# Attention phase, GpSimd layer-norm step: an extra small add into a new one-column SBUF tensor ahead of each normalising instruction

A Trainium2 kernel in raw Bass, reviewed for correctness before it was run.

## The reference

~~~python
import numpy as np
import jax
import jax.numpy as jnp
def _softmax(x, axis=-1):
    return jax.nn.softmax(x, axis=axis)
def _gelu(x):
    return jax.nn.gelu(x, approximate=True)
def _silu(x):
    return jax.nn.silu(x)
def _sigmoid(x):
    return jax.nn.sigmoid(x)
def _layernorm(x, axis=-1, eps=1e-05):
    m = jnp.mean(x, axis=axis, keepdims=True)
    v = jnp.var(x, axis=axis, keepdims=True)
    return (x - m) / jnp.sqrt(v + eps)
def _scatter_add(tgt, idx, src, axis=0):
    return tgt.at[idx].add(src)
def _segment_sum(src, seg, n):
    return jax.ops.segment_sum(src, seg, n)
kernel_name = 'mk_seq_preln_d1_jaxref_r4_605610'
def setup_inputs(seed: int=0):
    np.random.seed(seed)
    _w = jnp.asarray
    def _L0_attn_setup():
        import jax, jax.numpy as jnp
        import numpy as np
        HID, H, KV, D = (512, 16, 4, 128)
        ROPE_THETA = 10000.0
        GATE_NORM = 16.0
        def _rope_cos_sin(n, d, dtype=jnp.float32):
            inv_freq = 1.0 / ROPE_THETA ** (jnp.arange(0, d, 2, dtype=jnp.float32) / d)
            freqs = jnp.arange(n, dtype=jnp.float32)[:, None] * inv_freq[None, :]
            cos = jnp.cos(freqs).astype(dtype)[None, :, None, :]
            sin = jnp.sin(freqs).astype(dtype)[None, :, None, :]
            return (cos, sin)
        def _apply_rotary(x, cos, sin):
            x1, x2 = jnp.split(x, 2, axis=-1)
            return jnp.concatenate([x1 * cos - x2 * sin, x2 * cos + x1 * sin], axis=-1)
        def _forward(hidden_states, Wq, Wk, Wv, Wo):
            b, n, _ = hidden_states.shape
            groups = H // KV
            q = hidden_states @ Wq
            k = hidden_states @ Wk
            v = hidden_states @ Wv
            g = k
            q = q.reshape(b, n, H, D)
            k = k.reshape(b, n, KV, D)
            v = v.reshape(b, n, KV, D)
            g = g.reshape(b, n, KV, D)
            k = jnp.repeat(k, groups, axis=2)
            v = jnp.repeat(v, groups, axis=2)
            g = jnp.repeat(g, groups, axis=2)
            sq, sk, sv = (q, k, v)
            qs = jax.nn.softmax(q.astype(jnp.float32), axis=-1)
            ks = jax.nn.softmax(k.astype(jnp.float32), axis=-1)
            gl = jax.nn.log_sigmoid(g.astype(jnp.float32)) / GATE_NORM
            cos, sin = _rope_cos_sin(n, D)
            sq = _apply_rotary(sq, cos, sin)
            sk = _apply_rotary(sk, cos, sin)
            def step(S, inp):
                q_t, k_t, v_t, g_t = inp
                S = S * jnp.exp(g_t)[..., None] + k_t[..., None] * v_t[..., None, :]
                o_t = jnp.einsum('bhk,bhkv->bhv', q_t, S)
                return (S, o_t)
            xs = tuple((jnp.moveaxis(a, 1, 0) for a in (qs, ks, v, gl)))
            S0 = jnp.zeros((b, H, D, D), dtype=jnp.float32)
            _, o_gla = jax.lax.scan(step, S0, xs)
            o_gla = jnp.moveaxis(o_gla, 0, 1)
            scale = D ** (-0.5)
            scores = jnp.einsum('bqhd,bkhd->bhqk', sq, sk) * scale
            causal = jnp.tril(jnp.ones((n, n), dtype=bool))
            scores = jnp.where(causal[None, None], scores, jnp.finfo(scores.dtype).min)
            attn = jax.nn.softmax(scores, axis=-1)
            y = jnp.einsum('bhqk,bkhd->bqhd', attn, sv)
            o = 0.5 * y + 0.5 * o_gla
            o = o.reshape(b, n, H * D).astype(hidden_states.dtype)
            return o @ Wo
        key = jax.random.key(seed)
        k1, k2, k3, k4, k5 = jax.random.split(key, 5)
        s = 0.02
        return {'hidden_states': jax.random.normal(k1, (1, 512, HID), dtype=jnp.float32), 'Wq': jax.random.normal(k2, (HID, H * D), dtype=jnp.float32) * s, 'Wk': jax.random.normal(k3, (HID, KV * D), dtype=jnp.float32) * s, 'Wv': jax.random.normal(k4, (HID, KV * D), dtype=jnp.float32) * s, 'Wo': jax.random.normal(k5, (H * D, HID), dtype=jnp.float32) * s}
    _L0_attn_in = _L0_attn_setup()
    def _L0_ffn_setup():
        import math
        import jax, jax.numpy as jnp
        import numpy as np
        from jax import lax
        D = 512
        I = 256
        E = 32
        K = 4
        NG = 8
        TKG = 3
        NSH = 2
        SCALE = 2.5
        CF = 1.25
        B, S = (2, 512)
        def _router(x, router_w, e_bias):
            scores = jax.nn.sigmoid(x @ router_w.T)
            sc = scores + e_bias[None, :]
            T = x.shape[0]
            gs = sc.reshape(T, NG, E // NG)
            group_scores = lax.top_k(gs, 2)[0].sum(-1)
            _, gidx = lax.top_k(group_scores, TKG)
            gmask = jnp.zeros((T, NG), sc.dtype).at[jnp.arange(T)[:, None], gidx].set(1.0)
            smask = jnp.repeat(gmask, E // NG, axis=1)
            masked = jnp.where(smask > 0, sc, 0.0)
            _, topk_idx = lax.top_k(masked, K)
            topk_w = jnp.take_along_axis(scores, topk_idx, axis=1)
            topk_w = topk_w / (topk_w.sum(-1, keepdims=True) + 1e-20)
            topk_w = topk_w * SCALE
            return (topk_idx.astype(jnp.int32), topk_w)
        def _moe_forward(hidden_states, router_w, e_bias, W_gate, W_up, W_down, shared_gate, shared_up, shared_down):
            b, s, d = hidden_states.shape
            T = b * s
            C = int(math.ceil(CF * T / E))
            EC = E * C
            x = hidden_states.reshape(T, d)
            topk_idx, topk_w = _router(x, router_w, e_bias)
            expert_flat = topk_idx.reshape(-1)
            w_flat = topk_w.reshape(-1)
            tok_flat = jnp.repeat(jnp.arange(T, dtype=jnp.int32), K)
            sort_ix = jnp.argsort(expert_flat)
            e_sorted = expert_flat[sort_ix]
            tok_s = tok_flat[sort_ix]
            w_s = w_flat[sort_ix]
            counts = jnp.zeros(E, jnp.int32).at[e_sorted].add(1)
            group_start = jnp.concatenate([jnp.zeros(1, jnp.int32), jnp.cumsum(counts)[:-1].astype(jnp.int32)])
            pos = jnp.arange(T * K, dtype=jnp.int32) - group_start[e_sorted]
            valid = pos < C
            dest = e_sorted * C + jnp.where(valid, pos, 0)
            slots_token = jnp.zeros(EC, jnp.int32).at[dest].add(jnp.where(valid, tok_s, 0))
            slots_w = jnp.zeros(EC, w_s.dtype).at[dest].add(jnp.where(valid, w_s, 0.0))
            Xp = x[slots_token].reshape(E, C, d)
            G = jnp.einsum('ecd,edi->eci', Xp, W_gate)
            U = jnp.einsum('ecd,edi->eci', Xp, W_up)
            Y = jnp.einsum('eci,eid->ecd', jax.nn.silu(G) * U, W_down)
            Yf = Y.reshape(EC, d) * slots_w[:, None]
            out = jnp.zeros((T, d), x.dtype).at[slots_token].add(Yf)
            shared = jax.nn.silu(x @ shared_gate.T) * (x @ shared_up.T) @ shared_down.T
            return (out + shared).reshape(b, s, d)
        key = jax.random.key(seed)
        ks = jax.random.split(key, 8)
        def rn(k, shape, scale=0.02):
            return jax.random.normal(k, shape, jnp.float32) * scale
        return {'hidden_states': jax.random.normal(ks[0], (B, S, D), jnp.float32), 'router_w': rn(ks[1], (E, D)), 'e_bias': jnp.zeros((E,), jnp.float32), 'W_gate': rn(ks[2], (E, D, I)), 'W_up': rn(ks[3], (E, D, I)), 'W_down': rn(ks[4], (E, I, D)), 'shared_gate': rn(ks[5], (I * NSH, D)), 'shared_up': rn(ks[6], (I * NSH, D)), 'shared_down': rn(ks[7], (D, I * NSH))}
    _L0_ffn_in = _L0_ffn_setup()
    _d = {'L0_attn_hidden_states': _L0_attn_in['hidden_states'], 'L0_attn_Wq': _L0_attn_in['Wq'], 'L0_attn_Wk': _L0_attn_in['Wk'], 'L0_attn_Wv': _L0_attn_in['Wv'], 'L0_attn_Wo': _L0_attn_in['Wo'], 'L0_ffn_router_w': _L0_ffn_in['router_w'], 'L0_ffn_e_bias': _L0_ffn_in['e_bias'], 'L0_ffn_W_gate': _L0_ffn_in['W_gate'], 'L0_ffn_W_up': _L0_ffn_in['W_up'], 'L0_ffn_W_down': _L0_ffn_in['W_down'], 'L0_ffn_shared_gate': _L0_ffn_in['shared_gate'], 'L0_ffn_shared_up': _L0_ffn_in['shared_up'], 'L0_ffn_shared_down': _L0_ffn_in['shared_down']}
    _x0 = _d['L0_attn_hidden_states']
    _d['L0_attn_hidden_states'] = jax.random.normal(jax.random.fold_in(jax.random.key(seed), 1), (8, 512, 512), dtype=_x0.dtype)
    del _x0
    return _d
def reference(L0_attn_hidden_states, L0_attn_Wq, L0_attn_Wk, L0_attn_Wv, L0_attn_Wo, L0_ffn_router_w, L0_ffn_e_bias, L0_ffn_W_gate, L0_ffn_W_up, L0_ffn_W_down, L0_ffn_shared_gate, L0_ffn_shared_up, L0_ffn_shared_down):
    def _L0_attn_ref(hidden_states, Wq, Wk, Wv, Wo):
        import jax, jax.numpy as jnp
        import numpy as np
        HID, H, KV, D = (512, 16, 4, 128)
        ROPE_THETA = 10000.0
        GATE_NORM = 16.0
        def _rope_cos_sin(n, d, dtype=jnp.float32):
            inv_freq = 1.0 / ROPE_THETA ** (jnp.arange(0, d, 2, dtype=jnp.float32) / d)
            freqs = jnp.arange(n, dtype=jnp.float32)[:, None] * inv_freq[None, :]
            cos = jnp.cos(freqs).astype(dtype)[None, :, None, :]
            sin = jnp.sin(freqs).astype(dtype)[None, :, None, :]
            return (cos, sin)
        def _apply_rotary(x, cos, sin):
            x1, x2 = jnp.split(x, 2, axis=-1)
            return jnp.concatenate([x1 * cos - x2 * sin, x2 * cos + x1 * sin], axis=-1)
        def _forward(hidden_states, Wq, Wk, Wv, Wo):
            b, n, _ = hidden_states.shape
            groups = H // KV
            q = hidden_states @ Wq
            k = hidden_states @ Wk
            v = hidden_states @ Wv
            g = k
            q = q.reshape(b, n, H, D)
            k = k.reshape(b, n, KV, D)
            v = v.reshape(b, n, KV, D)
            g = g.reshape(b, n, KV, D)
            k = jnp.repeat(k, groups, axis=2)
            v = jnp.repeat(v, groups, axis=2)
            g = jnp.repeat(g, groups, axis=2)
            sq, sk, sv = (q, k, v)
            qs = jax.nn.softmax(q.astype(jnp.float32), axis=-1)
            ks = jax.nn.softmax(k.astype(jnp.float32), axis=-1)
            gl = jax.nn.log_sigmoid(g.astype(jnp.float32)) / GATE_NORM
            cos, sin = _rope_cos_sin(n, D)
            sq = _apply_rotary(sq, cos, sin)
            sk = _apply_rotary(sk, cos, sin)
            def step(S, inp):
                q_t, k_t, v_t, g_t = inp
                S = S * jnp.exp(g_t)[..., None] + k_t[..., None] * v_t[..., None, :]
                o_t = jnp.einsum('bhk,bhkv->bhv', q_t, S)
                return (S, o_t)
            xs = tuple((jnp.moveaxis(a, 1, 0) for a in (qs, ks, v, gl)))
            S0 = jnp.zeros((b, H, D, D), dtype=jnp.float32)
            _, o_gla = jax.lax.scan(step, S0, xs)
            o_gla = jnp.moveaxis(o_gla, 0, 1)
            scale = D ** (-0.5)
            scores = jnp.einsum('bqhd,bkhd->bhqk', sq, sk) * scale
            causal = jnp.tril(jnp.ones((n, n), dtype=bool))
            scores = jnp.where(causal[None, None], scores, jnp.finfo(scores.dtype).min)
            attn = jax.nn.softmax(scores, axis=-1)
            y = jnp.einsum('bhqk,bkhd->bqhd', attn, sv)
            o = 0.5 * y + 0.5 * o_gla
            o = o.reshape(b, n, H * D).astype(hidden_states.dtype)
            return o @ Wo
        return _forward(hidden_states, Wq, Wk, Wv, Wo)
    def _L0_ffn_ref(hidden_states, router_w, e_bias, W_gate, W_up, W_down, shared_gate, shared_up, shared_down):
        import math
        import jax, jax.numpy as jnp
        import numpy as np
        from jax import lax
        D = 512
        I = 256
        E = 32
        K = 4
        NG = 8
        TKG = 3
        NSH = 2
        SCALE = 2.5
        CF = 1.25
        B, S = (2, 512)
        def _router(x, router_w, e_bias):
            scores = jax.nn.sigmoid(x @ router_w.T)
            sc = scores + e_bias[None, :]
            T = x.shape[0]
            gs = sc.reshape(T, NG, E // NG)
            group_scores = lax.top_k(gs, 2)[0].sum(-1)
            _, gidx = lax.top_k(group_scores, TKG)
            gmask = jnp.zeros((T, NG), sc.dtype).at[jnp.arange(T)[:, None], gidx].set(1.0)
            smask = jnp.repeat(gmask, E // NG, axis=1)
            masked = jnp.where(smask > 0, sc, 0.0)
            _, topk_idx = lax.top_k(masked, K)
            topk_w = jnp.take_along_axis(scores, topk_idx, axis=1)
            topk_w = topk_w / (topk_w.sum(-1, keepdims=True) + 1e-20)
            topk_w = topk_w * SCALE
            return (topk_idx.astype(jnp.int32), topk_w)
        def _moe_forward(hidden_states, router_w, e_bias, W_gate, W_up, W_down, shared_gate, shared_up, shared_down):
            b, s, d = hidden_states.shape
            T = b * s
            C = int(math.ceil(CF * T / E))
            EC = E * C
            x = hidden_states.reshape(T, d)
            topk_idx, topk_w = _router(x, router_w, e_bias)
            expert_flat = topk_idx.reshape(-1)
            w_flat = topk_w.reshape(-1)
            tok_flat = jnp.repeat(jnp.arange(T, dtype=jnp.int32), K)
            sort_ix = jnp.argsort(expert_flat)
            e_sorted = expert_flat[sort_ix]
            tok_s = tok_flat[sort_ix]
            w_s = w_flat[sort_ix]
            counts = jnp.zeros(E, jnp.int32).at[e_sorted].add(1)
            group_start = jnp.concatenate([jnp.zeros(1, jnp.int32), jnp.cumsum(counts)[:-1].astype(jnp.int32)])
            pos = jnp.arange(T * K, dtype=jnp.int32) - group_start[e_sorted]
            valid = pos < C
            dest = e_sorted * C + jnp.where(valid, pos, 0)
            slots_token = jnp.zeros(EC, jnp.int32).at[dest].add(jnp.where(valid, tok_s, 0))
            slots_w = jnp.zeros(EC, w_s.dtype).at[dest].add(jnp.where(valid, w_s, 0.0))
            Xp = x[slots_token].reshape(E, C, d)
            G = jnp.einsum('ecd,edi->eci', Xp, W_gate)
            U = jnp.einsum('ecd,edi->eci', Xp, W_up)
            Y = jnp.einsum('eci,eid->ecd', jax.nn.silu(G) * U, W_down)
            Yf = Y.reshape(EC, d) * slots_w[:, None]
            out = jnp.zeros((T, d), x.dtype).at[slots_token].add(Yf)
            shared = jax.nn.silu(x @ shared_gate.T) * (x @ shared_up.T) @ shared_down.T
            return (out + shared).reshape(b, s, d)
        return _moe_forward(hidden_states, router_w, e_bias, W_gate, W_up, W_down, shared_gate, shared_up, shared_down)
    x = L0_attn_hidden_states
    x = x + _L0_attn_ref(_layernorm(x, axis=-1), L0_attn_Wq, L0_attn_Wk, L0_attn_Wv, L0_attn_Wo)
    x = x + _L0_ffn_ref(_layernorm(x, axis=-1), L0_ffn_router_w, L0_ffn_e_bias, L0_ffn_W_gate, L0_ffn_W_up, L0_ffn_W_down, L0_ffn_shared_gate, L0_ffn_shared_up, L0_ffn_shared_down)
    return x
_drawn_inputs = setup_inputs
def setup_inputs(seed=0):
    import zlib
    import numpy as np
    out = dict(_drawn_inputs(seed))
    spreads = {'L0_ffn_e_bias': (0.0, 0.324)}
    factors = {'L0_attn_Wq': 8.0,
     'L0_attn_Wk': 8.0,
     'L0_ffn_router_w': 2.976,
     'L0_ffn_W_gate': 2.787,
     'L0_ffn_W_up': 2.735,
     'L0_ffn_W_down': 2.732}
    for name, (base, spread) in spreads.items():
        noise = np.random.default_rng([zlib.crc32(name.encode()), seed]).standard_normal(out[name].shape)
        drawn = base * np.exp(spread * noise) if base else spread * noise
        out[name] = jnp.asarray(drawn.astype(out[name].dtype))
    for name, factor in factors.items():
        out[name] = (out[name] * factor).astype(out[name].dtype)
    return out
~~~

## The kernel before

This version passed the check below.

Parts that the change does not touch are left out, as marked.

~~~python
from contextlib import ExitStack
import concourse.bass as bass
import numpy as np
from concourse import mybir
P = 128
F32 = mybir.dt.float32
BF16 = mybir.dt.bfloat16
FP16 = mybir.dt.float16
I32 = mybir.dt.int32
U32 = mybir.dt.uint32
ALU = mybir.AluOpType
ACT = mybir.ActivationFunctionType
AX_X = mybir.AxisListType.X
DM = 512
DC = DM // P
HEADS = 16
KV = 4
G = HEADS // KV
DH = 128
HALF = DH // 2
SEQ = 512
NT = SEQ // P
SUB = 32
NSUB = P // SUB
EPS = 1e-5
GATE_NORM = 16.0
ROPE_THETA = 10000.0
HUGE = 3.0e38
NEG = -1.0e30
THREE = ((0, 0), (0, 1), (1, 0))
X_SCALE = 2.0 ** 10
W_SCALE = 2.0 ** 10
O_SCALE = 2.0 ** 8
def attention_phase(nc, x, w_q, w_k, w_v, w_o, consts, x2):
    B = x.shape[0]
    QK = (G + 1) * DH
    with ExitStack() as ctx:
        def sb(name, shape, dt=F32):
            return ctx.enter_context(nc.sbuf_tensor(name, shape, dt))
        def sem(name):
            return ctx.enter_context(nc.semaphore(name))
        wq = [sb(f"wq_{n}", [P, DC, HEADS * DH], FP16) for n in ("high", "low")]
        wkv = [sb(f"wkv_{n}", [P, DC, KV, 2 * DH], FP16) for n in ("high", "low")]
        wo = [sb(f"wo_{n}", [P, HEADS, DM], FP16) for n in ("high", "low")]
        rope = sb("rope", [P, NT, 2, HALF])
        ident = sb("ident", [P, P])
        upto = sb("upto", [P, P])
        beyond = sb("beyond", [P, P])
        keep = sb("keep", [P, P])
        ident_b = sb("ident_b", [P, P], BF16)
        future_b = sb("future_b", [P, P], BF16)
        qr_t = [sb(f"qr_t{n}", [P, G, SEQ]) for n in range(2)]
        kr_t = [sb(f"kr_t{n}", [P, SEQ]) for n in range(2)]
        val = [sb(f"val{n}", [P, NT, DH]) for n in range(2)]
        q_in = [sb(f"q_in{n}", [P, G, SEQ - P]) for n in range(2)]
        local = [sb(f"local{n}", [P, NT, G, P]) for n in range(2)]
        state = [sb(f"state{n}", [P, NT - 1, DH]) for n in range(2)]
        o_t = [sb(f"o_t_{n}", [P, G, SEQ], FP16) for n in ("high", "low")]
        x_in = sb("x_in", [P, NT, DM])
        x_acc = sb("x_acc", [P, NT, DM])
        x_t = [sb(f"x_t_{n}", [P, DC, SEQ], FP16) for n in ("high", "low")]
        parts = sb("parts", [P, 2, QK])
        qk = sb("qk", [P, QK])
        rot = sb("rot", [P, QK])
        soft = sb("soft", [P, QK])
        neg_top = sb("neg_top", [P, G + 1])
        tot = sb("tot", [P, G + 1])
        inv_tot = sb("inv_tot", [P, G + 1])
        logs = sb("logs", [P, DH])
        gate = sb("gate", [P, DH])
        decay = sb("decay", [P, (NSUB + 1) * P])
        keys = sb("keys", [P, 2 * P])
        span = sb("span", [P, 2 * P])
        k_dec = sb("k_dec", [P, NSUB, P])
        q_dec = sb("q_dec", [P, G, P])
        k_rest = sb("k_rest", [P, DH])
        prob = sb("prob", [P, 2, SEQ])
        prob_t = sb("prob_t", [P, NT, SEQ])
        neg_max = sb("neg_max", [P, G * NT])
        row_sum = sb("row_sum", [P, G * NT])
        inv_sum = sb("inv_sum", [P, G * NT])
        bn = sb("bn", [P, NT, 6])
        mv = sb("mv", [P, NT, 2])
        vpe = sb("vpe", [P, NT])
        rstd = sb("rstd", [P, NT])
        newton = sb("newton", [P, NT])
        qkv_ps = ctx.enter_context(nc.psum_tensor("qkv_ps", [P, 2 * 512], F32))
        tr_ps = [ctx.enter_context(nc.psum_tensor(f"tr_ps{n}", [P, 512], F32)) for n in range(2)]
        score_ps = [ctx.enter_context(nc.psum_tensor(f"score_ps{n}", [P, 512], F32)) for n in range(2)]
        out_ps = ctx.enter_context(nc.psum_tensor("out_ps", [P, 512], F32))
        prob_ps = [out_ps, ctx.enter_context(nc.psum_tensor("prob_ps", [P, 512], F32))]
        loaded = sem("constants_loaded")
        stage_loaded = [sem(f"stage_loaded{n}") for n in range(DC + 2)]
        w_high = sem("w_high")
        w_low = sem("w_low")
        masks_cast = sem("masks_cast")
        x_loaded = sem("x_loaded")
        x2_stored = sem("x2_stored")
        acc_loaded = sem("acc_loaded")
        stats_step = sem("stats_step")
        root_step = sem("root_step")
        newton_step = sem("newton_step")
        xn_ready = sem("xn_ready")
        xn_turned = sem("xn_turned")
        x_high_ready = sem("x_high_ready")
        x_t_ready = sem("x_t_ready")
        q_done = sem("q_done")
        kv_done = sem("kv_done")
        tops_ready = sem("tops_ready")
        cosines_ready = sem("cosines_ready")
        sines_ready = sem("sines_ready")
        logs_step = sem("logs_step")
        gate_ready = sem("gate_ready")
        qk_ready = sem("qk_ready")
        val_ready = sem("val_ready")
        exps_ready = sem("exps_ready")
        inv_ready = sem("inv_ready")
        rot_ready = sem("rot_ready")
        soft_ready = sem("soft_ready")
        keys_turned = sem("keys_turned")
        kr_t_ready = sem("kr_t_ready")
        keys_copied = sem("keys_copied")
        span_ready = sem("span_ready")
        diffs_ready = sem("diffs_ready")
        decay_ready = sem("decay_ready")
        queries_turned = sem("queries_turned")
        qr_t_ready = sem("qr_t_ready")
        soft_turned = sem("soft_turned")
# ... lines 129 to 149 left out
        PROJECTION = (0, 1, 3, 2)
        ALL_LOADS = 16 * 5
# ... lines 152 to 155 left out
        STAGES = len(stage)
# ... lines 157 to 180 left out
        def _(sp):
            sp.dma_start(x_in[:], x[0].rearrange("(i p) d -> p i d", p=P)).then_inc(x_loaded, 16)
            sp.dma_start(rope[:], consts["rope"].rearrange("(i p) a d -> p i a d", p=P)).then_inc(loaded, 16)
            for to, name in ((ident, "ident"), (upto, "upto"), (beyond, "beyond"), (keep, "keep")):
                sp.dma_start(to[:], consts[name]).then_inc(loaded, 16)
            for n in range(DC):
# ... lines 187 to 197 left out
                sp.dma_start(x_in[:], x[b].rearrange("(i p) d -> p i d", p=P)).then_inc(x_loaded, 16)
            def store(b):
                for n in range(2):
                    sp.wait_ge(x2_added[n], KV * (NT // 2) * (b + 1))
                sp.dma_start(x2[b].rearrange("(i p) d -> p i d", p=P), x_acc[:]).then_inc(x2_stored, 16)
            def next_acc(b):
                sp.wait_ge(x2_stored, 16 * b)
                sp.dma_start(x_acc[:], x[b].rearrange("(i p) d -> p i d", p=P)).then_inc(acc_loaded, 16)
            if B > 1:
                next_in(1)
            if B > 2:
                with sp.Fori(0, B - 2) as b:
                    next_in(b + 2)
                    store(b)
                    next_acc(b + 1)
            if B > 1:
                store(B - 2)
                next_acc(B - 1)
            store(B - 1)
            sp.wait_ge(x2_stored, 16 * B)
        @block.gpsimd
        def _(pool):
            pool.wait_ge(loaded, ALL_LOADS)
            def rope_sines(a, i):
                pool.wait_ge(qk_ready, a + 1)
                pool.wait_ge(rot_ready, a)
                nc.gpsimd.tensor_tensor(parts[:, 1, :].rearrange("p (h d) -> p h d", d=HALF),
                                        qk[:].rearrange("p (h d) -> p h d", d=HALF),
                                        rope[:, i, 1:2, :].to_broadcast([P, 2 * (G + 1), HALF]), ALU.mult).then_inc(sines_ready, 1)
            def rotate(a):
                pool.wait_ge(cosines_ready, a + 1)
                pool.wait_ge(sines_ready, a + 1)
                pool.wait_ge(keys_turned, a)
                pool.wait_ge(queries_turned, a)
                xc = parts[:, 0, :].rearrange("p (h s d) -> p h s d", s=2, d=HALF)
                xs = parts[:, 1, :].rearrange("p (h s d) -> p h s d", s=2, d=HALF)
                r = rot[:].rearrange("p (h s d) -> p h s d", s=2, d=HALF)
                nc.gpsimd.tensor_tensor(r[:, :, 0, :], xc[:, :, 0, :], xs[:, :, 1, :], ALU.subtract)
                nc.gpsimd.tensor_tensor(r[:, :, 1, :], xc[:, :, 1, :], xs[:, :, 0, :], ALU.add).then_inc(rot_ready, 1)
            def differences(a):
                pool.wait_ge(keys_copied, a + 1)
                pool.wait_ge(q_dec_ready, a)
                pool.wait_ge(k_dec_ready, a)
                run = keys[:, P:2 * P]
                runs = run.rearrange("p (c s) -> p c s", s=SUB)
                mid = runs[:, :, SUB // 2 - 1:SUB // 2]
                nc.gpsimd.tensor_tensor(decay[:, 0:NSUB * P].rearrange("p (c s) -> p c s", s=P),
                                        mid.to_broadcast([P, NSUB, P]),
                                        run.unsqueeze(1).to_broadcast([P, NSUB, P]), ALU.subtract)
                nc.gpsimd.tensor_tensor(decay[:, NSUB * P:(NSUB + 1) * P].rearrange("p (c s) -> p c s", s=SUB),
                                        runs, mid.to_broadcast([P, NSUB, SUB]), ALU.subtract).then_inc(diffs_ready, 1)
            def decayed_keys(a):
                pool.wait_ge(decay_ready, a + 1)
                pool.wait_ge(local_done, a)
                nc.gpsimd.tensor_tensor(k_dec[:], decay[:, 0:NSUB * P].rearrange("p (c s) -> p c s", s=P),
                                        keys[:, 0:P].unsqueeze(1).to_broadcast([P, NSUB, P]), ALU.mult).then_inc(k_dec_ready, 1)
            def key_rest(ua, i):
                a, n = NT * ua + i, (NT - 1) * ua + i
                pool.wait_ge(span_ready, a + 1)
                pool.wait_ge(update_done, n)
                pool.wait_ge(soft_ready, a + 1)
                nc.gpsimd.tensor_tensor(k_rest[:], span[:, P:2 * P], soft[:, G * DH:QK], ALU.mult).then_inc(k_rest_ready, 1)
            def norm(b, i):
                pool.wait_ge(newton_step, 8 * b + 8)
                pool.wait_ge(x_loaded, 16 * (b + 1))
                nc.gpsimd.tensor_scalar(x_in[:, i, :], x_in[:, i, :], mv[:, i, 0:1], rstd[:, i:i + 1],
                                        ALU.subtract, ALU.mult).then_inc(xn_ready, 1)
            def head():
                for i in range(NT):
                    norm(0, i)
            def unit(c, b, g, prepare, more):
                ua, p = (0, 0) if c is None else (c + 1, (g + 1) % 2)
                if prepare and c is not None:
                    pool.wait_ge(attended, G * c)
                for s in range(NT):
                    if more and g == KV - 2:
                        norm(b + 1, s)
                    if prepare and s:
                        differences(NT * ua + s - 1)
                        key_rest(ua, s - 1)
                        decayed_keys(NT * ua + s - 1)
                    if prepare:
                        rope_sines(NT * ua + s, s)
                        rotate(NT * ua + s)
                if prepare:
                    differences(NT * ua + NT - 1)
                    decayed_keys(NT * ua + NT - 1)
            each_sequence(pool, head, unit)
        @block.scalar
        def _(act):
            act.preload_act_table_set("natural_log_exp_and_others")
            def split_high(n):
                if n < STAGES:
                    act.wait_ge(stage_loaded[n], 16)
                else:
                    act.wait_ge(stage_loaded[n - STAGES + 1], 32)
                whole, (high, low) = weight_parts(n)
                nc.scalar.activation(high, whole, ACT.Copy, scale=W_SCALE).then_inc(w_high, 1)
            def root(b):
                act.wait_ge(stats_step, (2 * NT + 1) * (b + 1))
                nc.scalar.activation(rstd[:], vpe[:], ACT.Ln).then_inc(root_step, 1)
                act.wait_ge(root_step, 2 * b + 1)
                nc.scalar.activation(rstd[:], rstd[:], ACT.Exp, scale=-0.5).then_inc(root_step, 1)
            def turned_x(b, i, bank):
                act.wait_ge(xn_turned, NT * b + i + 1)
                nc.scalar.activation(x_t[0][:, :, i * P:(i + 1) * P], bank[:].rearrange("p (c t) -> p c t", c=DC),
                                     ACT.Copy, scale=X_SCALE).then_inc(x_high_ready, 1)
            def head():
                root(0)
                for i in range(NT):
                    turned_x(0, i, tr_ps[i % 2])
                for n in range(STAGES):
                    split_high(n)
                act.wait_ge(w_low, STAGES)
            def exponent(c, h, i):
                n, k, j, w = block_index(c, h, i), use_index(c, h, i), NT * h + i, P * (i + 1)
                act.wait_ge(max_ready, n + 1)
                act.wait_ge(prob_turned[i % 2], k)
                nc.scalar.activation(prob[:, i % 2, 0:w], score_ps[i % 2][:, 0:w], ACT.Exp, bias=neg_max[:, j:j + 1],
                                     accum_out=row_sum[:, j:j + 1]).then_inc(exp_ready[i % 2], 1)
            def past(c, h, i):
                act.wait_ge(diag_ready, block_index(c, h, i) + 1)
                act.wait_ge(attended, G * c + h)
                nc.scalar.copy(prob_t[:, 0:i, i * P:(i + 1) * P],
                               prob_ps[i % 2][:, 0:i * P].rearrange("p (j t) -> p j t", t=P)).then_inc(past_copied, 1)
            def out_copy(c, h):
                act.wait_ge(attended, G * c + h + 1)
                act.wait_ge(projected, NT * c)
                nc.scalar.activation(o_t[0][:, h, :], out_ps[:], ACT.Copy, scale=O_SCALE).then_inc(o_high_ready, 1)
            def take_products(a, p, i):
                act.wait_ge(q_done, a + 1)
# ... lines 329 to 403 left out
        def _(dve):
            dve.wait_ge(loaded, ALL_LOADS)
            nc.vector.tensor_copy(ident_b[:], ident[:]).then_inc(masks_cast, 1)
            nc.vector.tensor_scalar(future_b[:], beyond[:], NEG * GATE_NORM, None, ALU.mult).then_inc(masks_cast, 1)
            def split_low(n):
# ... lines 409 to 415 left out
            def variances(b):
# ... lines 417 to 421 left out
                dve.wait_ge(stats_step, (2 * NT + 1) * b + 2 * NT)
                nc.vector.tensor_scalar(vpe[:], mv[:, :, 1], EPS, None, ALU.add).then_inc(stats_step, 1)
            def refine(b):
                dve.wait_ge(root_step, 2 * b + 2)
                dve.wait_ge(stats_step, (2 * NT + 1) * (b + 1))
                for r in range(2):
# ... lines 428 to 433 left out
                    dve.wait_ge(newton_step, n + 2)
                    nc.vector.tensor_scalar(newton[:], newton[:], -0.5, 1.5, ALU.mult, ALU.add).then_inc(newton_step, 1)
                    dve.wait_ge(newton_step, n + 3)
                    nc.vector.tensor_tensor(rstd[:], rstd[:], newton[:], ALU.mult).then_inc(newton_step, 1)
# ... lines 438 to 464 left out
            def diagonal(c, h, i, p):
# ... lines 466 to 468 left out
                nc.vector.tensor_tensor(prob_t[:, i, i * P:(i + 1) * P], prob_ps[i % 2][:, i * P:(i + 1) * P],
                                        local[p][:, i, h, :], ALU.add).then_inc(diag_ready, 1)
            def feature_max(a):
                dve.wait_ge(qk_ready, a + 1)
# ... lines 473 to 496 left out
            def apply_decays(a, ua, i, p):
# ... lines 498 to 507 left out
                if i < NT - 1:
                    n = (NT - 1) * ua + i
                    dve.wait_ge(update_done, n + 1)
                    if i:
                        dve.wait_ge(state_ready, n)
                        nc.vector.scalar_tensor_tensor(out=state[p][:, i, :], in0=state[p][:, i - 1, :],
                                                       scalar=span[:, P - 1:P],
                                                       in1=tr_ps[1][:, 0:DH], op0=ALU.mult, op1=ALU.add).then_inc(state_ready, 1)
                    else:
                        nc.vector.tensor_copy(state[p][:, 0, :], tr_ps[1][:, 0:DH]).then_inc(state_ready, 1)
# ... lines 518 to 526 left out
            def residual(c, b, g, tiles, bank=None):
                for i in tiles:
# ... lines 529 to 533 left out
                    nc.vector.scalar_tensor_tensor(out=x_acc[:, i, :], in0=(bank or score_ps[i % 2])[:],
                                                   scalar=0.5 / (O_SCALE * W_SCALE), in1=x_acc[:, i, :], op0=ALU.mult,
                                                   op1=ALU.add).then_inc(x2_added[i % 2], 1)
            def unit(c, b, g, prepare, more):
                ua, p = (0, 0) if c is None else (c + 1, (g + 1) % 2)
# ... lines 539 to 604 left out
        def _(pe):
            pe.wait_ge(loaded, ALL_LOADS)
            pe.wait_ge(masks_cast, 2)
            def turn_x(b, i, bank):
                pe.wait_ge(xn_ready, NT * b + i + 1)
                for d in range(DC):
                    ins = nc.tensor.transpose(bank[:, d * P:(d + 1) * P], x_in[:, i, d * P:(d + 1) * P], ident[:])
                ins.then_inc(xn_turned, 1)
            def turn_next_x(c, b, i):
# ... lines 614 to 636 left out
            def turn_probs(c, h, i):
# ... lines 638 to 643 left out
                for j in range(i + 1):
                    ins = nc.tensor.transpose(prob_ps[i % 2][:, j * P:(j + 1) * P], prob[:, i % 2, j * P:(j + 1) * P], ident[:])
                ins.then_inc(prob_turned[i % 2], 1)
            def attend(c, h, p):
# ... lines 648 to 700 left out
            def turn_features(a):
# ... lines 702 to 704 left out
                pe.wait_ge(local_ready, a)
                nc.tensor.transpose(tr_ps[0][:, 0:P], rot[:, G * DH:QK], ident[:])
                nc.tensor.transpose(tr_ps[0][:, P:2 * P], soft[:, G * DH:QK], ident[:])
                nc.tensor.matmul(tr_ps[0][:, 2 * P:3 * P], gate[:], upto[:], start=True, stop=True)
                nc.tensor.matmul(tr_ps[0][:, 3 * P:4 * P], beyond[:], gate[:], start=True, stop=True).then_inc(keys_turned, 1)
            def turn_queries(a, ua, i, c, b, g, more):
# ... lines 711 to 716 left out
                for h in range(G):
                    ins = nc.tensor.transpose(tr_ps[1][:, h * P:(h + 1) * P], rot[:, h * P:(h + 1) * P], ident[:])
                ins.then_inc(queries_turned, 1)
            def linear(a, ua, i, p):
                pe.wait_ge(keys_copied, a + 1)
                pe.wait_ge(kr_t_ready, a + 1)
                for h in range(G):
                    ins = nc.tensor.transpose(tr_ps[0][:, h * P:(h + 1) * P], soft[:, h * P:(h + 1) * P], ident[:])
                ins.then_inc(soft_turned, 1)
                if i < NT - 1:
# ... lines 727 to 806 left out
E_ = 32
GROUPS = 8
TOP_GROUPS = 3
K = 4
FF = 256
FC = FF // P
SH = 512
SC = SH // P
ROUTE_SCALE = 2.5
FAR = 1.0e6
PICKED = -1.0e30
H_SCALE = 2.0 ** 6
# ... lines 819 to 824 left out
def routing_phase(nc, x2, router_w, e_bias, shared_gate, shared_up, shared_down, consts, y, base_dram, pairs_dram):
    B = x2.shape[0]
    T = B * SEQ
    cap = capacity(T)
    ROUTE_STEPS = 55
    n_ct, ct = slot_tiles(cap)
    GE = E_ // GROUPS
    with ExitStack() as ctx:
        def sb(name, shape, dt=F32):
            return ctx.enter_context(nc.sbuf_tensor("r_" + name, shape, dt))
        def sem(name):
            return ctx.enter_context(nc.semaphore("r_" + name))
        ident = sb("ident", [P, P])
        before = sb("before", [P, P])
        before_b = sb("before_b", [P, P], BF16)
# ... lines 840 to 887 left out
        pair_now = sb("pair_now", [P, NT, K, 2])
        spare = sb("spare", [P, 2])
        sk_i = sb("sk_i", [P, NT, K], I32)
        wsum = sb("wsum", [P, NT])
        tr_ps = [ctx.enter_context(nc.psum_tensor(f"r_tr_ps{n}", [P, 512], F32)) for n in range(2)]
        gate_ps = [ctx.enter_context(nc.psum_tensor(f"r_gate_ps{n}", [P, 512], F32)) for n in range(2)]
        up_ps = [ctx.enter_context(nc.psum_tensor(f"r_up_ps{n}", [P, 512], F32)) for n in range(2)]
        down_ps = gate_ps
        lg_ps = ctx.enter_context(nc.psum_tensor("r_lg_ps", [P, NT, E_], F32))
        pos_ps = ctx.enter_context(nc.psum_tensor("r_pos_ps", [P, NT, E_], F32))
# ... lines 898 to 936 left out
        ALL_LOADS = 16 * 9
# ... lines 938 to 946 left out
        def _(sp):
            sp.dma_start(xb[:], x2[0].rearrange("(i p) d -> p i d", p=P)).then_inc(x_loaded, 16)
            sp.dma_start(no_pair[:], consts["no_pair"]).then_inc(loaded, 16)
            for to, name in ((ident, "ident"), (before, "before")):
                sp.dma_start(to[:], consts[name]).then_inc(loaded, 16)
            sp.dma_start(rw[:], router_w).then_inc(loaded, 16)
# ... lines 953 to 977 left out
            sp.wait_ge(spare_rows_cleared, 16)
        @block.gpsimd
        def _(pool):
            pool.wait_ge(loaded, ALL_LOADS)
            pool.wait_ge(table_cleared, 16)
            pool.wait_ge(cast, 4)
            def y_low(b):
                for i in range(NT):
                    t = slice(i * P, (i + 1) * P)
                    pool.wait_ge(up_done, SC * b)
                    pool.wait_ge(y_high_ready, NT * b + i + 1)
                    nc.gpsimd.tensor_tensor(y_part[1][:, :, t], y_t[:, :, t], y_part[0][:, :, t], ALU.subtract).then_inc(y_low_ready, 1)
            def sequence(b, last):
                for f in range(SC):
                    pool.wait_ge(down_done, NT * b)
                    pool.wait_ge(h_high_ready, SC * b + f + 1)
                    nc.gpsimd.tensor_tensor(h_part[1][:, f, :], h[:, f, :], h_part[0][:, f, :], ALU.subtract).then_inc(h_low_ready, 1)
                if not last:
                    y_low(b + 1)
                pool.wait_ge(loaded, ALL_LOADS)
                pool.wait_ge(scattered, 16 * NT * K * b)
                nc.gpsimd.tensor_copy(pair_now[:, :, :, 0], token[:, bass.ts(b, NT), :]).then_inc(token_copied, 1)
                pool.wait_ge(token_copied, b + 1)
                pool.wait_ge(slots_ready, b + 1)
                nc.gpsimd.tensor_tensor(spare[:, 1:2], spare[:, 0:1], spare[:, 0:1], ALU.add)
                for i in range(NT):
                    for k in range(K):
# ... lines 1005 to 1066 left out
        def _(pe):
            pe.wait_ge(loaded, ALL_LOADS)
            pe.wait_ge(cast, 3)
            for d in range(DC):
                ins = nc.tensor.transpose(tr_ps[0][:, d * E_:(d + 1) * E_], rw[:, d * P:(d + 1) * P], ident[0:E_, 0:E_])
            ins.then_inc(rw_turned, 1)
            pe.wait_ge(rw_ready, 1)
            pe.wait_ge(shared_loaded, 16 * 3)
            for n in range(3):
                for q in range(4):
# ... lines 1077 to 1079 left out
                    for d in range(4):
                        ins = nc.tensor.transpose(gate_ps[m % 2][:, d * P:(d + 1) * P], raw[n][:, q, d * P:(d + 1) * P], ident[:])
                    ins.then_inc(w_turned, 1)
            pe.wait_ge(w_ready, 12)
            def turn(b):
                for i in range(NT):
                    pe.wait_ge(yn_ready, NT * b + i + 1)
                    pe.wait_ge(y_high_ready, NT * b + (i - 1 if i >= 2 else 0))
                    for d in range(DC):
                        ins = nc.tensor.transpose(tr_ps[i % 2][:, d * P:(d + 1) * P], yn[:, i, d * P:(d + 1) * P], ident[:])
                    ins.then_inc(yn_turned, 1)
            def logits(b):
# ... lines 1092 to 1137 left out
        def _(dve):
# ... lines 1139 to 1142 left out
            nc.vector.memset(zeros[:], 0.0).then_inc(zeros_ready, 1)
            nc.vector.memset(spare[:], 0.0).then_inc(cast, 1)
            dve.wait_ge(cast, 3)
            def statistics(b):
# ... lines 1147 to 1154 left out
                dve.wait_ge(stats_step, base + 2 * NT)
                nc.vector.tensor_scalar(vpe[:], mv[:, :, 1], EPS, None, ALU.add).then_inc(stats_step, 1)
            def normalise(b):
                dve.wait_ge(root_step, 2 * b + 2)
                dve.wait_ge(stats_step, (2 * NT + 1) * (b + 1))
                for r in range(2):
# ... lines 1161 to 1165 left out
                    dve.wait_ge(newton_step, n + 2)
                    nc.vector.tensor_scalar(newton[:], newton[:], -0.5, 1.5, ALU.mult, ALU.add).then_inc(newton_step, 1)
                    dve.wait_ge(newton_step, n + 3)
                    nc.vector.tensor_tensor(rstd[:], rstd[:], newton[:], ALU.mult).then_inc(newton_step, 1)
# ... lines 1170 to 1187 left out
            def group_scores(b):
                nonlocal now, steps
                now, steps = b, 0
                dve.wait_ge(score_ready, b + 1)
                step(tt(biased[:], score[:], over_tiles(bias[:]), ALU.add))
                pairs = biased[:].rearrange("p i (g q r) -> p (i g) q r", q=GE // 2, r=2)
                step(tt(hi[:], pairs[:, :, :, 0], pairs[:, :, :, 1], ALU.max))
# ... lines 1195 to 1199 left out
                step(tt(g2[:], g2[:], g3[:], ALU.max))
                step(tt(gsf, gsf, g2[:], ALU.add))
            def best_groups(b):
                for i in range(NT):
# ... lines 1204 to 1212 left out
                step(ins)
                step(tt(beats[:], beats[:], ties[:], ALU.add))
                step(nc.vector.tensor_reduce(rank[:], beats[:], AX_X, ALU.add))
                step(nc.vector.tensor_scalar(rank[:], rank[:], float(TOP_GROUPS), None, ALU.is_lt))
                step(tt(v[:].rearrange("p i (g q) -> p (i g) q", q=GE), biased[:].rearrange("p i (g q) -> p (i g) q", q=GE),
                        rank[:].unsqueeze(2).to_broadcast([P, NT * GROUPS, GE]), ALU.mult))
            def picks(ks):
                for k in ks:
# ... lines 1221 to 1225 left out
                    step(nc.vector.scalar_tensor_tensor(out=v[:], in0=hot[:, :, k, :], scalar=PICKED, in1=v[:],
                                                        op0=ALU.mult, op1=ALU.add))
            def count_picks(b):
                dve.wait_ge(places_done, b)
                step(nc.vector.tensor_scalar(cand[:], v[:], 0.5 * PICKED, None, ALU.is_lt))
                for i in range(NT):
                    nc.vector.tensor_copy(seen_b[:, i, :], seen[:])
                    step(tt(seen[:], seen[:], cand[:, i, :], ALU.add))
                nc.vector.tensor_copy(picked[:], cand[:]).then_inc(picks_ready, 1)
            def pick_weights(b):
                dve.wait_ge(scattered, 16 * NT * K * b)
                step(tt(prod[:], hot[:], score[:].unsqueeze(2).to_broadcast([P, NT, K, E_]), ALU.mult))
                step(nc.vector.tensor_reduce(wk[:], prod[:], AX_X, ALU.add))
                step(nc.vector.tensor_reduce(wsum[:], wk[:], AX_X, ALU.add))
                step(nc.vector.tensor_scalar(wsum[:], wsum[:], 1e-20, None, ALU.add))
                step(nc.vector.reciprocal(wsum[:], wsum[:]))
                step(tt(wk[:], wk[:], wsum[:].unsqueeze(2).to_broadcast([P, NT, K]), ALU.mult))
            def pick_slots(b):
                dve.wait_ge(places_done, b + 1)
                step(nc.vector.tensor_scalar(over[:], pos_ps[:], float(cap), FAR, ALU.is_ge, ALU.mult))
                step(tt(slot[:], pos_ps[:], over_tiles(first[:]), ALU.add))
                step(tt(slot[:], slot[:], over[:], ALU.add))
                step(tt(prod[:], hot[:], slot[:].unsqueeze(2).to_broadcast([P, NT, K, E_]), ALU.mult))
                step(nc.vector.tensor_reduce(sk[:], prod[:], AX_X, ALU.add))
                step(nc.vector.tensor_scalar(pair_now[:, :, :, 1], wk[:], ROUTE_SCALE / (H_SCALE * W_SCALE), None, ALU.mult))
                nc.vector.tensor_copy(sk_i[:], sk[:]).then_inc(slots_ready, 1)
# ... lines 1252 to 1261 left out
            def residual(b, i):
                dve.wait_ge(xr_loaded, 16 * (b + 1))
                dve.wait_ge(down_done, NT * b + i + 1)
                nc.vector.scalar_tensor_tensor(out=xr[:, i, :], in0=down_ps[i % 2][:], scalar=1.0 / (O_SCALE * W_SCALE),
                                               in1=xr[:, i, :], op0=ALU.mult, op1=ALU.add).then_inc(summed, 1)
            def head(b):
                statistics(b)
# ... lines 1269 to 1298 left out
def expert_phase(nc, y, w_gate, w_up, w_down, consts, pairs_dram, acc_dram, out):
    T = y.shape[0] * SEQ
    cap = capacity(T)
    n_ct, ct = slot_tiles(cap)
    UNROLL = 4
    ROUNDS = E_ // UNROLL
    yf = y.rearrange("b t d -> (b t) d")
    out_rows = out.rearrange("b t d -> (b t) d")
    with ExitStack() as ctx:
        def sb(name, shape, dt=F32):
            return ctx.enter_context(nc.sbuf_tensor("e_" + name, shape, dt))
        def sem(name):
            return ctx.enter_context(nc.semaphore("e_" + name))
        def sems(name, n):
            return [sem(f"{name}{i}") for i in range(n)]
        def banks(name):
            return [ctx.enter_context(nc.psum_tensor(f"e_{name}{n}", [P, 512], F32)) for n in range(2)]
        ident = sb("ident", [P, P])
        spare = sb("spare", [P, 1 + 2 * UNROLL])
        who = sb("who", [E_, cap, 2])
        who_i = sb("who_i", [ct, n_ct, E_], I32)
# ... lines 1320 to 1376 left out
        def _(sp):
            sp.dma_start(who[:].rearrange("e c o -> e (c o)"), pairs_dram.rearrange("(e c) o -> e (c o)", e=E_)).then_inc(loaded, 16)
            sp.dma_start(ident[:], consts["ident"]).then_inc(loaded, 16)
            def load(r, n, first):
                e = UNROLL * r + n
# ... lines 1382 to 1398 left out
            sp.wait_ge(copied_out, 32)
        @block.gpsimd
        def _(pool):
            for n in range(UNROLL):
                for j in range(n_ct):
                    nc.gpsimd.memset(xg[n][j][:], 0.0)
            nc.gpsimd.memset(spare[:], 0.0).then_inc(cleared, 1)
            pool.wait_ge(cleared, 1)
            pool.wait_ge(who_ready, 1)
            def gather(r, n, first):
                pool.wait_ge(gathered[n], 16 * n_ct * r)
                pool.wait_ge(who_ready, 1)
                nc.gpsimd.tensor_copy(now[n][:], who_i[:, :, bass.ds(UNROLL * r + n, 1)].rearrange("p j e -> p (j e)")).then_inc(now_ready, 1)
                pool.wait_ge(now_ready, UNROLL * r + n + 1)
                if not first:
                    pool.wait_ge(turned, n_ct * (UNROLL * (r - 1) + n + 1))
                nc.gpsimd.tensor_tensor(spare[:, 1 + n:2 + n], spare[:, 0:1], spare[:, 0:1], ALU.add)
                for j in range(n_ct):
                    pool.indirect_dma_start(xg[n][j][:], None, yf, bass.IndirectOffsetOnAxis(ap=now[n][:, j:j + 1], axis=0),
                                            bounds_check=T - 1, oob_is_err=False).then_inc(gathered[n], 16)
            def add(r, n, first):
                e = UNROLL * r + n
                pool.wait_ge(yo_ready, n_ct * (e + 1))
                nc.gpsimd.tensor_copy(goal[n][:], who_i[:, :, bass.ds(e, 1)].rearrange("p j e -> p (j e)")).then_inc(goal_ready, 1)
                pool.wait_ge(goal_ready, e + 1)
                if n:
                    pool.wait_ge(added[n - 1], 16 * n_ct * (r + 1))
                elif not first:
                    pool.wait_ge(added[UNROLL - 1], 16 * n_ct * r)
                nc.gpsimd.tensor_tensor(spare[:, 1 + UNROLL + n:2 + UNROLL + n], spare[:, 0:1], spare[:, 0:1], ALU.add)
                for j in range(n_ct):
                    pool.indirect_dma_start(acc_dram, bass.IndirectOffsetOnAxis(ap=goal[n][:, j:j + 1], axis=0), yo[n][:, j, :], None,
                                            bounds_check=T + cap - 1, oob_is_err=True, compute_op=ALU.add).then_inc(added[n], 16)
            for n in range(UNROLL):
                gather(0, n, True)
            for n in range(UNROLL):
                gather(1, n, False)
                add(0, n, True)
            with pool.Fori(2, ROUNDS) as r:
                for n in range(UNROLL):
                    gather(r, n, False)
                    add(r - 1, n, False)
            for n in range(UNROLL):
                add(ROUNDS - 1, n, False)
        @block.scalar
        def _(act):
# ... lines 1445 to 1538 left out
        def _(pe):
            pe.wait_ge(loaded, 32)
            for o in range(2):
                for j in range(n_ct):
                    ins = nc.tensor.transpose(gate_ps[o][0:ct, j * E_:(j + 1) * E_], who[:, j * ct:(j + 1) * ct, o], ident[0:E_, 0:E_])
            ins.then_inc(who_turned, 1)
            pe.wait_ge(who_ready, 2)
            def turn(r, n):
                e = UNROLL * r + n
                pe.wait_ge(gathered[n], 16 * n_ct * (r + 1))
                for j in range(n_ct):
                    pe.wait_ge(xp_ready, n_ct * e + max(j - 1, 0))
                    for d in range(DC):
                        ins = nc.tensor.transpose(tr_ps[j % 2][:, d * ct:(d + 1) * ct], xg[n][j][:, d * P:(d + 1) * P],
                                                  ident[0:ct, 0:ct])
                    ins.then_inc(turned, 1)
            def down(r, n):
# ... lines 1556 to 1587 left out
def host_constants():
# ... lines 1589 to 1591 left out
    return {
        "rope": np.stack([np.cos(ang), np.sin(ang)], 1).astype(np.float32),
        "ident": np.eye(P, dtype=np.float32),
        "upto": (at[:, None] <= at[None, :]).astype(np.float32) / np.float32(GATE_NORM),
        "beyond": (at[:, None] > at[None, :]).astype(np.float32) / np.float32(GATE_NORM),
# ... lines 1597 to 1610 left out
def block_kernel(nc, a, consts, out):
    x = a["L0_attn_hidden_states"]
    B = x.shape[0]
    cap = capacity(B * SEQ)
    def scratch(name, shape, dt=F32):
        return nc.dram_tensor(name, shape, dt, kind="Internal").ap()
# ... lines 1617 to 1624 left out
_INS = ["L0_attn_hidden_states", "L0_attn_Wq", "L0_attn_Wk", "L0_attn_Wv", "L0_attn_Wo", "L0_ffn_router_w",
        "L0_ffn_e_bias", "L0_ffn_W_gate", "L0_ffn_W_up", "L0_ffn_W_down", "L0_ffn_shared_gate", "L0_ffn_shared_up",
        "L0_ffn_shared_down"]
def kernel(**inputs):
# ... lines 1629 to 1632 left out
    for name in _INS:
        a = np.ascontiguousarray(inputs[name])
        arrays[f"in_{name}_dram"] = a
        ins[name] = nc.dram_tensor(f"in_{name}_dram", a.shape, mybir.dt.from_np(a.dtype), kind="ExternalInput").ap()
    shape = inputs["L0_attn_hidden_states"].shape
    for name, a in host_constants2(shape[0] * shape[1]).items():
        arrays[f"const_{name}_dram"] = a
        consts[name] = nc.dram_tensor(f"const_{name}_dram", a.shape, mybir.dt.from_np(a.dtype), kind="ExternalInput").ap()
    out = nc.dram_tensor("out_0_dram", shape, F32, kind="ExternalOutput").ap()
# ... lines 1642 to 1645 left out
~~~

## The change

Before GpSimd normalises a 128-token tile of `x_in`, it now runs a small add of a constant column into a new `spare` tensor. The add stands after the waits on `newton_step` and `x_loaded`, so one engine instruction separates those waits from the `tensor_scalar` that reads the per-partition scalars `mv` and `rstd`. The routing and expert phases already place such an instruction ahead of their indirect DMAs. The result of the add is not used.

~~~diff
--- before.py
+++ after.py
@@ -59,8 +59,9 @@
         x_in = sb("x_in", [P, NT, DM])
         x_acc = sb("x_acc", [P, NT, DM])
         x_t = [sb(f"x_t_{n}", [P, DC, SEQ], FP16) for n in ("high", "low")]
         parts = sb("parts", [P, 2, QK])
+        spare = sb("spare", [P, 1])
         qk = sb("qk", [P, QK])
         rot = sb("rot", [P, QK])
         soft = sb("soft", [P, QK])
         neg_top = sb("neg_top", [P, G + 1])
@@ -259,8 +260,9 @@
                 nc.gpsimd.tensor_tensor(k_rest[:], span[:, P:2 * P], soft[:, G * DH:QK], ALU.mult).then_inc(k_rest_ready, 1)
             def norm(b, i):
                 pool.wait_ge(newton_step, 8 * b + 8)
                 pool.wait_ge(x_loaded, 16 * (b + 1))
+                nc.gpsimd.tensor_tensor(spare[:], ident[:, 0:1], ident[:, 0:1], ALU.add)
                 nc.gpsimd.tensor_scalar(x_in[:, i, :], x_in[:, i, :], mv[:, i, 0:1], rstd[:, i:i + 1],
                                         ALU.subtract, ALU.mult).then_inc(xn_ready, 1)
             def head():
                 for i in range(NT):
~~~

## The check

The check is the build for the chip, then a run in the instruction-level simulator with its race detector on. The run must end, and the outputs must be finite and agree with the reference within bounds. The ways it can end:

A. it passes
B. a data race: two accesses to the same memory (SBUF, PSUM or DRAM) that nothing orders, a PSUM bank conflict among them
C. a semaphore race: a wait that different increments can meet, or an increment or clear that is not ordered with a wait and can change what the wait sees
D. deadlock or hang: instructions wait on each other for ever, whether the build finds the cycle, the simulator stops, or the run times out
E. NaN or inf turns up in an output or on the way
F. wrong values: finite, but they differ from the reference by more than the check allows
G. a read of memory that was never written or still holds another tile's data, or an access out of bounds
H. the build refuses the kernel: no space, an operand or instruction that the hardware rules do not allow, or a check of the builder such as low-precision accumulation
I. the chip stops the program with an error

## The review, before the run

The change adds one SBUF tensor and one GpSimd instruction per `norm` call. No semaphore, wait or existing operand changes.

**Counts.** The new add has no `then_inc`. `xn_ready` still rises once per `norm`, so `pe.wait_ge(xn_ready, NT * b + i + 1)` sees the same values as before. No wait is added, so no new cycle can form.

**Inputs of the add.** `ident` comes by DMA, and GpSimd opens with `pool.wait_ge(loaded, ALL_LOADS)`. That is 16 * 5, which covers `rope` and the four masks. Nothing in the code shown rewrites `ident`, and the PE only reads it. Both add inputs are the same column, so their start partitions agree. The values are 0 and 1, so the sum is finite.

**Output of the add.** Nothing reads `spare`, so no value can reach an output and there is no read of unwritten memory. The normalise that follows touches `x_in`, `mv` and `rstd` only.

**Space.** The listed SBUF tensors come to about 211,400 bytes per partition:
- the weights take 81,920;
- the double-buffered head tensors `qr_t`, `kr_t`, `val`, `q_in`, `local` and `state` take 56,320;
- the remaining tensors take about 73,100.

The Trainium skill's SBUF page leaves about 208 KiB after the descriptor scratch. About 1.4 KB is free. A column of 4 bytes fits, even if padded to 32 or 64. Every tensor allocated after it is fp32, so a 4-byte shift breaks no alignment. The name `spare` does not clash, because the other phases prefix theirs with `r_` and `e_`.

**Legality.** A GpSimd `tensor_tensor` add on SBUF fp32 [128, 1] operands has the same form as the dummy adds in the other two phases.

**Least trusted place: repeated writes of the same column.** Every `norm` writes `spare[:]`.

In `unit`, successive writes are separated by waits that GpSimd's own later work must satisfy:
- after `norm(b + 1, 0)`, `rotate` waits on `sines_ready`, which the following `rope_sines` raises;
- for later tiles, `decayed_keys` waits on `decay_ready`, which depends on the `diffs_ready` raised after the spare write.

In `head` there is no such wait. Four calls run back to back. Their waits, `newton_step >= 8` and `x_loaded >= 16`, are already met after the first call. Writes 1 to 4 of `spare` are therefore ordered only by program order on GpSimd.

Whether that is a race depends on how a same-engine write after write is judged. Against it, the expert phase gives each dummy add its own column (`spare[:, 1 + n:2 + n]`), and GpSimd waits on its own semaphores elsewhere, as in `pool.wait_ge(rot_ready, a)`.

For it, the two writes use the same partitions and the same address. The skill's GPSIMD page says each core serves its own 16 partitions and starts the next instruction only after its share of the last. Its hazard is a read of partitions that another core wrote, and no instruction reads `spare`.

The passing version also relies on same-engine order elsewhere. `tensor_copy(seen_b[:, i, :], seen[:])` is followed by a write of `seen` with no wait between. `rotate` signals only its second half. The first is a write after read and the second is completion order, so neither settles a write after write.

**End of phase.** Later GpSimd instructions that signal follow every spare write, so in-order completion covers the reuse of that SBUF by the routing phase.

**Numerics.** These are unchanged.

Chances: A 0.56, B 0.36, C 0.01, D 0.01, E 0.01, F 0.01, G 0.01, H 0.02, I 0.01.

Forecast: A

## The result

The version failed with a data race.

~~~text
RaceCondition: Single-core race (core 0)
WRITE(spare) without proper synchronization with prior op WRITE(spare) which is Pool instruction #6, but this WRITE is only synchronized with Pool instructions through #4.
Prior Instruction I-126 :  PL TensorTensor wait:S[x_loaded]>=16 out=[dt.float32@spare_set:[[1, 128], [1, 1]]] in=[dt.float32@ident_set:[[128, 128], [1, 1]], dt.float32@ident_set:[[128, 128], [1, 1]]] op=AluOpType.add 
Current Instruction I-130 :  PL TensorTensor wait:S[x_loaded]>=16 out=[dt.float32@spare_set:[[1, 128], [1, 1]]] in=[dt.float32@ident_set:[[128, 128], [1, 1]], dt.float32@ident_set:[[128, 128], [1, 1]]] op=AluOpType.add 
~~~

## The repair

A later version passed the same check. Against the failing version:

~~~diff
--- before.py
+++ after.py
@@ -253,21 +253,22 @@
                 nc.gpsimd.tensor_tensor(k_dec[:], decay[:, 0:NSUB * P].rearrange("p (c s) -> p c s", s=P),
                                         keys[:, 0:P].unsqueeze(1).to_broadcast([P, NSUB, P]), ALU.mult).then_inc(k_dec_ready, 1)
             def key_rest(ua, i):
                 a, n = NT * ua + i, (NT - 1) * ua + i
                 pool.wait_ge(span_ready, a + 1)
                 pool.wait_ge(update_done, n)
                 pool.wait_ge(soft_ready, a + 1)
                 nc.gpsimd.tensor_tensor(k_rest[:], span[:, P:2 * P], soft[:, G * DH:QK], ALU.mult).then_inc(k_rest_ready, 1)
             def norm(b, i):
-                pool.wait_ge(newton_step, 8 * b + 8)
-                pool.wait_ge(x_loaded, 16 * (b + 1))
-                nc.gpsimd.tensor_tensor(spare[:], ident[:, 0:1], ident[:, 0:1], ALU.add)
+                if i == 0:
+                    pool.wait_ge(newton_step, 8 * b + 8)
+                    pool.wait_ge(x_loaded, 16 * (b + 1))
+                    nc.gpsimd.tensor_tensor(spare[:], ident[:, 0:1], ident[:, 0:1], ALU.add)
                 nc.gpsimd.tensor_scalar(x_in[:, i, :], x_in[:, i, :], mv[:, i, 0:1], rstd[:, i:i + 1],
                                         ALU.subtract, ALU.mult).then_inc(xn_ready, 1)
             def head():
                 for i in range(NT):
                     norm(0, i)
             def unit(c, b, g, prepare, more):
                 ua, p = (0, 0) if c is None else (c + 1, (g + 1) % 2)
                 if prepare and c is not None:
                     pool.wait_ge(attended, G * c)
~~~

## Why

The fault is the added line `nc.gpsimd.tensor_tensor(spare[:], ident[:, 0:1], ident[:, 0:1], ALU.add)` inside `norm`. Every call of `norm` writes the same one-column tensor, and the add carries no `then_inc`.

The two instructions named in the message both wait for `S[x_loaded]>=16`. The wait is `pool.wait_ge(x_loaded, 16 * (b + 1))`, so the value 16 means b = 0. Those are the calls that `head` makes, `for i in range(NT): norm(0, i)`, four in a row with nothing else between them.

Each call waits on two semaphores. `newton_step` is raised by the Vector engine for the statistics of the sequence, and `x_loaded` is raised by the DMA from the sync engine. With b = 0 the thresholds are 8 and 16 in all four calls.

A later call therefore waits for nothing that an earlier call on GpSimd had to finish first. The only semaphore GpSimd raises here is `xn_ready`, and among the lines shown the PE waits on it, not GpSimd. Program order is all that stands between one write of `spare` and the next. The detector does not accept that for this pair: it says the second write is synchronized with Pool instructions only through #4, while the earlier write is #6.

The version before the change did not show this. In it, each `norm` call wrote only its own slice, `x_in[:, i, :]`, so the back-to-back calls shared no written bytes.

The repair puts the add under `if i == 0`. In both callers `i` is a Python integer from `range(NT)`, so the test is settled at build time and `head` emits one write of `spare` instead of four. The unordered pair no longer exists. No ordering is added; the repeated access is removed. That is a cure for `head`, not a way round the check.

The two waits move under the same condition. That does not remove the race, since both are on other engines' progress and have the same thresholds for all four tiles of a sequence. Dropping them for tiles 1 to 3 is safe: those tiles follow tile 0 on the same in-order queue, so the thresholds have already been met.

The repair also drops the adds for later tiles of `norm(b + 1, s)` in `unit`. There GpSimd passes waits that depend on its own later work, such as `pool.wait_ge(sines_ready, a + 1)` in `rotate` on units that prepare. The failing run stopped in `head`, so it does not show whether those writes would have been reported too. The passing run shows that one write per sequence is accepted.

Two things stay open. The numbering of Pool instructions cannot be counted out from the message, so which two of the four calls collided is not settled. Whether the add serves any purpose is not settled either: the version without it passed the check.

## On a chip

Harm to the output is not to be expected on a chip: each add stores the same sum of the same `ident` column at the same address, and nothing shown in the attention phase reads `spare`, so the order of the writes cannot matter. This rests on the code; no chip run is shown.

## The review in hindsight

The review found the exact place. It wrote that in `head` the writes "are therefore ordered only by program order on GpSimd", gave B 0.36, and still chose A.

The step that went wrong begins "For it, the two writes use the same partitions and the same address." That argues about what the cores would do, while the detector asks whether the two accesses are synchronized, and for this pair program order did not count. It was assumed that the detector credits same-engine order for a write after a write. The precedents offered were a write after read and a completion order, and the review itself said that "neither settles a write after write".

The printed code leaned the other way. In the expert phase each dummy add has its own column and follows `pool.wait_ge(now_ready, UNROLL * r + n + 1)` or a wait on `goal_ready`, semaphores that GpSimd raises itself. In the routing phase `pool.wait_ge(token_copied, b + 1)` does the same before `spare[:, 1:2]` is rewritten. All these waits make the next use of the column follow GpSimd's own earlier work. The four calls in `head` have no such wait.

Nothing in the run speaks against the checks of counts, space, inputs and numerics, but the run stopped at the race in `head`; the repaired version, with the same tensor and the same add, passed.

## What to carry to other kernels

When an instruction is added to a helper that is called several times in a row, ask what it writes and whether each call writes the same bytes. In raw semaphore code the race detector reported a write after a write on one GpSimd queue, even with equal values that nothing reads. Give each call its own bytes, put between the writes a wait on a semaphore that the earlier write raises, or issue the instruction once for the whole run of calls; here the last passed, and the other two were not run. A wait on another engine can order such a pair only if what it waits for cannot happen before the earlier write has finished.
